# A change to a kernel

A Trainium2 kernel in raw Bass. Each change is traced through the code before it is run; then its result is given, and at the end why.

## The inputs

From the reference program:

~~~python
kernel_name = 'mk_adaln_attn_ffn_d2_seqx_r8_88fc5b'
~~~

The reference program's inputs, by name, type and shape:

~~~text
x: float32 [32, 32, 128]
itok_B_0_8: int32 [32]
itok_B_2_61: int32 [32]
itok_B_0_2: int32 [32]
L0_cond_W1: float32 [10, 128, 32]
L0_cond_b1: float32 [10, 32]
L0_cond_W2: float32 [10, 32, 128]
L0_cond_b2: float32 [10, 128]
L0_cond_gamma: float32 [10, 128]
L0_cond_beta: float32 [10, 128]
L0_attn_Wq: float32 [128, 128]
L0_attn_bq: float32 [128]
L0_attn_Wk: float32 [128, 128]
L0_attn_bk: float32 [128]
L0_attn_Wv: float32 [128, 128]
L0_attn_bv: float32 [128]
L0_attn_Wo: float32 [128, 128]
L0_attn_bo: float32 [128]
L0_cond2_weight: float32 [64, 128, 128]
L0_cond2_bias: float32 [64, 128]
L0_ffn_W1: float32 [128, 512]
L0_ffn_b1: float32 [512]
L0_ffn_A1: float32 [3, 128, 8]
L0_ffn_B1: float32 [3, 8, 512]
L0_ffn_R1: float32 [128, 3]
L0_ffn_W2: float32 [512, 128]
L0_ffn_b2: float32 [128]
L0_ffn_A2: float32 [3, 512, 8]
L0_ffn_B2: float32 [3, 8, 128]
L0_ffn_R2: float32 [512, 3]
L1_cond_expert_wi: float32 [4, 128, 512]
L1_cond_expert_wo: float32 [4, 512, 128]
L1_cond_share_wi: float32 [3, 128, 512]
L1_cond_share_wo: float32 [3, 512, 128]
L1_cond_gate_vecs: float32 [3, 4]
L1_cond_gate_w1: float32 [512, 128]
L1_cond_gate_w2: float32 [128, 4]
L1_attn_Wq: float32 [8, 128, 128]
L1_attn_bq: float32 [8, 128]
L1_attn_Wk: float32 [8, 128, 128]
L1_attn_bk: float32 [8, 128]
L1_attn_Wv: float32 [8, 128, 128]
L1_attn_bv: float32 [8, 128]
L1_attn_Wo: float32 [8, 128, 128]
L1_attn_bo: float32 [8, 128]
L1_attn_ln1_s: float32 [8, 128]
L1_attn_ln1_b: float32 [8, 128]
L1_attn_W1: float32 [8, 128, 512]
L1_attn_b1: float32 [8, 512]
L1_attn_W2: float32 [8, 512, 128]
L1_attn_b2: float32 [8, 128]
L1_attn_ln2_s: float32 [8, 128]
L1_attn_ln2_b: float32 [8, 128]
L1_cond2_wi: float32 [5, 128, 512]
L1_cond2_wo: float32 [5, 512, 128]
L1_cond2_swi: float32 [2, 128, 512]
L1_cond2_swo: float32 [2, 512, 128]
L1_cond2_g1: float32 [384, 128]
L1_cond2_g2: float32 [128, 3]
L1_ffn_q_node_w: float32 [15, 128]
L1_ffn_q_node_b: float32 [15]
L1_ffn_q_w1: float32 [16, 128, 64]
L1_ffn_q_b1: float32 [16, 64]
L1_ffn_q_w2: float32 [16, 64, 128]
L1_ffn_q_b2: float32 [16, 128]
L1_ffn_k_node_w: float32 [15, 128]
L1_ffn_k_node_b: float32 [15]
L1_ffn_k_w1: float32 [16, 128, 64]
L1_ffn_k_b1: float32 [16, 64]
L1_ffn_k_w2: float32 [16, 64, 128]
L1_ffn_k_b2: float32 [16, 128]
L1_ffn_v_node_w: float32 [15, 128]
L1_ffn_v_node_b: float32 [15]
L1_ffn_v_w1: float32 [16, 128, 64]
L1_ffn_v_b1: float32 [16, 64]
L1_ffn_v_w2: float32 [16, 64, 128]
L1_ffn_v_b2: float32 [16, 128]
~~~

## The kernel

This version passes the check below. Parts that the changes do not touch are left out, as marked.

~~~python
from contextlib import ExitStack
import numpy as np
import concourse.bass as bass
from concourse import mybir
F32 = mybir.dt.float32
BF16 = mybir.dt.bfloat16
F32R = mybir.dt.float32r
I32 = mybir.dt.int32
ALU = mybir.AluOpType
ACT = mybir.ActivationFunctionType
AX_X = mybir.AxisListType.X
P = 128
B, S, D = 32, 32, 128
HALVES = (0, 1)
HB = B // 2
HT = HB * S
TILES = HT // P
# ... lines 18 to 20 left out
HEADS, HD = 16, 8
QUAD = 32
HPQ = QUAD // HD
HG = HEADS // HPQ
GB = 4
NG = HB // GB
CATS = 64
FF = 512
FC = FF // P
ME, MR = 3, 8
MER = ME * MR
L1E, L1S = 4, 3
TYPES = 3
L2S = 2
LAYERS = 8
TREES, LEAVES, LEAFW = 3, 16, 64
NODES = LEAVES - 1
# ... lines 38 to 41 left out
LV = 7 + FC
V_BQ, V_BK, V_BV, V_S1, V_B1, V_S2, V_B2, V_FF = range(8)
R_LEAF = LV * LAYERS
# ... lines 45 to 57 stand in the diff
    k[:, K_IOTA] = p
    for c in range(LCH):
# ... lines 60 to 70 left out
    for h in range(HEADS):
        ang = np.concatenate([h * inv, h * inv])
        for d in range(HD):
            row = h * HD + d
            rot[row, row] = np.cos(ang[d])
            rot[row, row + 1 if d % 2 == 0 else row - 1] = -np.sin(ang[d]) if d % 2 == 0 else np.sin(ang[d])
    k[:, K_ROPEQ:K_ROPEQ + P] = rot.T / np.sqrt(HD)
# ... lines 78 to 93 stand in the diff
        self.eng, self.sem, self.n, self.base = eng, sem, 0, None
    def step(self, ins):
        ins.then_inc(self.sem, 1)
        self.n += 1
    def sync(self):
        self.eng.wait_ge(self.sem, self.n if self.base is None else self.base + self.n)
    def link(self, ins):
        self.step(ins)
        self.sync()
# ... lines 103 to 109 left out
def network(nc, I, konst, out):
    ctx = ExitStack()
    with ctx:
        def sb(name, shape, dt=F32):
            return ctx.enter_context(nc.sbuf_tensor(name, shape, dt))
        kc = sb("kc", [P, K_END])
        ident, rope_q, rope_k = (kc[:, k:k + P] for k in (K_IDENT, K_ROPEQ, K_ROPEK))
        vmask = kc[:, K_VMASK:K_VMASK + P]
        rows0 = sb("rows0", [R_END0, P])
        cols0 = sb("cols0", [P, R_END0])
        rows = sb("rows", [P, P])
        cols = sb("cols", [P, P])
        ids = sb("ids", [P, 3, B], I32)
        idf = sb("idf", [P, 3, B])
        ones = sb("ones", [1, P])
# ... lines 125 to 130 left out
        type_mask = sb("type_mask", [P, TYPES, B])
# ... lines 132 to 147 left out
        NE1 = L1S + L1E
        gate1 = sb("gate1", [P, L1S + 1, D])
        gate2 = sb("gate2", [P, L1S + 1])
        gate1b = sb("gate1b", [P, L2S + 1, D])
        gate2b = sb("gate2b", [P, L2S + 1])
        gvec = sb("gvec", [TYPES, 3, L1E])
        gred = sb("gred", [TYPES, 4])
        type_coef = sb("type_coef", [P, L1E, B])
        wl = [sb(f"wl{s}", [P, 4 * D + 2 * FF]) for s in range(2)]
        vl = [sb(f"vl{s}", [P, LV]) for s in range(2)]
        bias3 = sb("bias3", [3, 2 * LAYERS, D], BF16)
# ... lines 159 to 166 stand in the diff
        xt = [sb(f"xt{n}", [P, 2, TILES, D]) for n in range(2)]
        cf = sb("cf", [P, 2, HT])
# ... lines 169 to 174 left out
        small = sb("small", [P, 2, 64])
        small2 = sb("small2", [P, 2, 64])
# ... lines 177 to 187 stand in the diff
            def sb_once(name, shape):
                return once.enter_context(nc.sbuf_tensor(name, shape, F32))
            big = sb_once("big", [P, B * D])
# ... lines 191 to 193 left out
            arena = sb_once("arena", [P, NE1, 2, FF])
# ... lines 195 to 210 left out
        ps = [ctx.enter_context(nc.psum_tensor(f"ps{h}", [P, BANKS, HT], F32)) for h in HALVES]
# ... lines 212 to 215 left out
        S_ = Sems()
        names = """ld_rb p_rb p_own ld_const ld_ids ld_x ld_rows0 ld_rows ld_a1 ld_a ld_b ld_cat ld_c ld_d ld_gv ld_e ld_f0 ld_f1 ld_g ld_h st_out
            dve k_mem p_mm p_mmc p_keyb p_hot
            p_gw
# ... lines 220 to 230 stand in the diff
        def w_tree(t):
            w = tree_v[:, :] if t == 2 else big[:, t * 2 * LFC * P:(t + 1) * 2 * LFC * P]
            return w.rearrange("p (a c n) -> p a c n", a=2, c=LFC)
        def tok(h, i):
            return slice(i * P, (i + 1) * P)
        def z(h, n, k=1):
            return Z[h][:, n, :] if k == 1 else Z[h][:, n:n + k, :]
        def by_batch(ap):
            return ap.rearrange("p (b s) -> p b s", s=S)
        def row_part(n):
            return row_parts[:, n * 2 * LAYERS * D:(n + 1) * 2 * LAYERS * D]
        def spread(ap, n):
            return ap.unsqueeze(len(ap.shape)).to_broadcast([*ap.shape, n])
# ... lines 244 to 247 left out
        def norm_count(l, h, n):
            first = isinstance(l, int) and l == 0
            last = isinstance(l, int) and l == LAYERS - 1
# ... lines 251 to 271 left out
        def _(sp):
            def load(dst, src, sem):
# ... lines 274 to 280 stand in the diff
                load(ids[:, n, :], row(name).to_broadcast([P, B]), "ld_ids")
            sp.wait_ge(S_["k_mem"], 3)
# ... lines 283 to 330 left out
            load(w2f[:, :, :], I["L0_ffn_W2"].rearrange("(c p) n -> p c n", p=P), "ld_d")
            def load_ffns(wi, wo, n, at, sem):
                load(arena[:, at:at + n, 0, :], I[wi][0:n].rearrange("e d f -> d e f"), sem)
# ... lines 334 to 341 stand in the diff
                one = bass.ds(l, 1)
                for n, q in enumerate("qkvo"):
# ... lines 344 to 354 left out
            sp.wait_ge(S_["p_mmc"], PREP["cols"])
            for s in range(2):
                load_layer(s, s)
# ... lines 358 to 377 stand in the diff
                    load_layer(it * 2 + (2 + s), s)
            for h in HALVES:
                sp.wait_ge(S_["h_fin"], h + 1)
# ... lines 381 to 384 left out
        def _(pool):
# ... lines 386 to 388 left out
            nc.gpsimd.memset(ones[:, :], 1.0).then_inc(S_["k_mem"], 1)
# ... lines 390 to 400 left out
            for n in range(2 * NG):
# ... lines 402 to 406 left out
                src = cf[:, h][:, g * GB * S:(g + 1) * GB * S].rearrange("p (b s) -> p b s", s=S)
# ... lines 408 to 413 left out
            def split_weights(k, ffns):
                for f in ffns:
                    if f >= 2:
                        pool.wait_ge(S_[k + "_acc"], 2 * (f - 1))
                    split(arena[:, f].rearrange("p a n -> p (a n)"), lambda part: w_part(f, part), k + "_w")
            pool.wait_ge(S_["b_ctx"], 2)
            pool.wait_ge(S_["ld_e"], 16 * (4 + L1S + L1E))
# ... lines 421 to 429 left out
            last = LAYERS - 1
            for h, n in ((1, 0), (0, 1)):
                root(norm_count(last, h, n) + 2, h)
            pool.wait_ge(S_["ld_g"], 16 * (4 + L2S + TYPES))
# ... lines 434 to 440 stand in the diff
                pool.wait_ge(S_["g_out"], h + 1)
                split(cf[:, h], lambda part: (xn_r, xf_r)[part][:, h], "h_xl")
        @block.scalar
        def _(act):
            def copy(dst, src, sem):
                nc.scalar.activation(dst, src, ACT.Copy).then_inc(S_[sem], 1)
            def linear(dst, src, bias, scale=1.0):
                return nc.scalar.activation(dst, src, ACT.Identity, bias=bias, scale=scale)
            for h in HALVES:
                act.wait_ge(S_["x_tr"], h + 1)
                copy(xf[:, h], ps[h][:, 3, :], "x_f")
            act.wait_ge(S_["p_mm"], PREP["cols0"])
            copy(cols0[:, :], ps[0][:, 0, 0:R_END0], "p_mmc")
            for c in range(LCH):
                m = min(P, LANGS * ADIM - c * P)
                for h in HALVES:
                    act.wait_ge(S_["a_hid"], 2 * c + h + 1)
                    nc.scalar.activation(z(h, c)[0:m, :], ps[h][0:m, c, :], ACT.Relu,
                                         bias=cols0[0:m, R_ADAPT + c:R_ADAPT + c + 1]).then_inc(S_["a_relu"], 1)
            act.wait_ge(S_["p_mm"], PREP["watt"])
            copy(w_att[:, :, :].rearrange("p a n -> p (a n)"), ps[1][:, 0, :], "p_mmc")
            act.wait_ge(S_["p_mm"], PREP["rope"])
            copy(rope_bias[:, :], ps[0][:, 1, 0:2], "p_mmc")
            act.wait_ge(S_["p_mm"], PREP["bat"])
            copy(batch_cols[:, :, :].rearrange("p a b -> p (a b)"), ps[0][:, 2, 0:3 * B], "p_mmc")
            act.wait_ge(S_["p_mm"], PREP["cols"])
# ... lines 467 to 489 left out
            def mixture(r):
                for h in HALVES:
                    act.wait_ge(S_["d_z"], 2 * (2 * r + h) + 1)
                    nc.scalar.activation(logit[:, h], logit[:, h], ACT.Exp).then_inc(S_["d_e"], 1)
# ... lines 494 to 498 left out
            nc.scalar.activation(gvec[:, 1, :], gvec[:, 1, :], ACT.Exp, scale=10.0,
                                 accum_out=gred[:, 1:2]).then_inc(S_["p_gw"], 1)
            for c in range(FC):
                for h in HALVES:
                    act.wait_ge(S_["d_hid"], 2 * c + h + 1)
                    nc.scalar.activation(z(h, c), ps[h][:, c % 3, :], ACT.Relu).then_inc(S_["d_relu"], 1)
            mixture(1)
            act.wait_ge(S_["p_mm"], PREP["coef"])
            copy(type_coef[:, :, :].rearrange("p e b -> p (e b)"), ps[0][:, 2, 0:L1E * B], "p_mmc")
            for h in HALVES:
# ... lines 509 to 533 stand in the diff
            def feature_maps(l, h, s):
                nc.scalar.preload_act_table_set("natural_log_exp_and_others")
                for bank, bias, dst, sem in ((2, V_BK, 6, "f_k"), (0, V_BQ, 4, "f_q")):
                    act.wait_ge(S_[sem], l * 2 + (h + 1))
                    nc.scalar.activation(z(h, dst), ps[h][:, bank, :], ACT.Exp, bias=col(bias, s)).then_inc(S_["f_exp"], 1)
# ... lines 539 to 541 left out
            def ratio(l, h):
# ... lines 543 to 546 left out
                nc.scalar.activation(z(h, 10), z(h, 10), ACT.Exp, scale=-1.0).then_inc(S_["f_ratio"], 1)
# ... lines 548 to 550 left out
            def affine(l, h, s):
                act.wait_ge(S_["f_tr"], norm_count(l, h, 0))
                linear(cf[:, h], ps[h][:, 1, :], col(V_B1, s), col(V_S1, s)).then_inc(S_["f_x"], 1)
            def gelu_h(l, h, s, chunks):
                for c in chunks:
                    act.wait_ge(S_["f_w1"], l * (2 * FC) + (h * FC + c + 1))
                    nc.scalar.activation(z(h, c), ps[h][:, FFN_BANK[c], :], ACT.Gelu_apprx_tanh,
                                         bias=col(V_FF + c, s)).then_inc(S_["f_h"], 1)
# ... lines 559 to 584 left out
            last = LAYERS - 1
            segment(last, 1, 1, last, 0, 1)
# ... lines 587 to 604 stand in the diff
                    act.wait_ge(S_["h_hid"], 2 * n + h + 1)
                    if n >= 3:
# ... lines 607 to 614 stand in the diff
                        act.wait_ge(S_["h_acc"], 2 * g + h + 1)
                        copy(z(h, g), ps[h][:, 2 + g % 2, :], "h_accc")
            for h in HALVES:
                act.wait_ge(S_["h_sub"], h + 1)
                nc.scalar.activation(z(h, 3)[:, 0:HT // 4], z(h, 3)[:, 0:HT // 4], ACT.Exp,
                                     scale=float(1.0 / np.sqrt(D))).then_inc(S_["h_exp"], 1)
        @block.vector
        def _(dve):
# ... lines 623 to 625 left out
            dve.wait_ge(S_["ld_const"], 16)
# ... lines 627 to 631 left out
            V.tensor_scalar(cat_hot[:, :], idf[:, 1, :], iota, None, ALU.is_equal).then_inc(S_["p_hot"], 1)
            V.tensor_scalar(type_hot[:, :], idf[:, 2, :], iota, None, ALU.is_equal).then_inc(S_["p_hot"], 1)
# ... lines 634 to 699 left out
            def scores(n):
                h, g = n % 2, n // 2
                dve.wait_ge(S_["b_sc"], n + 1)
                sc = ps[h][:, (3, 0)[g % 2], :]
# ... lines 704 to 728 left out
            def mixture(r):
                zr = [ps[h][:, (1, 0)[r], :].rearrange("p (i k) -> p i k", i=TILES) for h in HALVES]
                for h in HALVES:
# ... lines 732 to 742 left out
                    V.tensor_tensor(zg[:, h, :, 0:MER].rearrange("p i (e r) -> p i e r", e=ME),
                                    zr[h][:, :, 0:MER].rearrange("p i (e r) -> p i e r", e=ME),
                                    spread(logit[:, h], MR), ALU.mult).then_inc(S_["d_z"], 1)
# ... lines 746 to 749 left out
            V.tensor_scalar(gvec[:, 1, :], gvec[:, 0, :], gred[:, 0:1], None, ALU.subtract).then_inc(S_["p_gw"], 1)
# ... lines 751 to 754 left out
            V.tensor_copy(gwide[:, :, :], spread(gvec[:, 2, :], P)).then_inc(S_["p_gw"], 1)
# ... lines 756 to 758 left out
                residual(h, ps[h][:, 1, :], xt[1], xt[0], "d_res")
            def x_rest(k, copied, bank):
# ... lines 761 to 812 stand in the diff
                ksum, kv = small[:, h, 0:HB], small[:, h, HB:2 * HB]
                dve.wait_ge(S_["f_exp"], l * 4 + (2 * h + 1))
                own.link(V.tensor_scalar(z(h, 6), z(h, 6), 1.0, 1.0, ALU.min, ALU.subtract))
# ... lines 816 to 863 left out
            lead = own.n
# ... lines 865 to 872 left out
            last = LAYERS - 1
# ... lines 874 to 876 left out
            norm_scale(last, 1, 1)
            affine(last, 1, 1)
            for h in HALVES:
# ... lines 880 to 897 stand in the diff
                    dve.wait_ge(S_["h_lbc"], 2 * t + h + 1)
                    dve.wait_ge(S_["h_relu"], 2 * n + h + 1)
                    V.scalar_tensor_tensor(z(h, 8 + n % 3), z(h, 12 + t), kc[:, K_LEAF + c:K_LEAF + c + 1], z(h, 4 + n % 3),
                                           ALU.is_equal, ALU.mult).then_inc(S_["h_mask"], 1)
            for h in HALVES:
                own.step(V.memset(z(h, 12), 0.0))
            for h in HALVES:
                dve.wait_ge(S_["h_s"], h + 1)
                sc = grouped(ps[h][:, 0, 0:TILES * S])
                own.link(V.tensor_reduce(small[:, h, 0:TILES], sc, AX_X, ALU.max))
                V.tensor_tensor(grouped(z(h, 3)[:, 0:TILES * S]), sc, spread(small[:, h, 0:TILES], S), ALU.subtract
                                ).then_inc(S_["h_sub"], 1)
            for h in HALVES:
                dve.wait_ge(S_["h_exp"], h + 1)
# ... lines 912 to 926 left out
        def _(pe):
            T = nc.tensor
            def turn(dst, srcs, sem, n=P, m=P):
                for i, s in enumerate(srcs):
                    ins = T.transpose(dst[:, i * P:(i + 1) * P], s, ident)
                ins.then_inc(S_[sem], 1)
            def keep_warm(n, bank):
                for _ in range(n):
                    T.matmul(bank, filler[:, :].to_broadcast([P, P]), filler[:, :].to_broadcast([P, HT]), start=True, stop=True)
# ... lines 936 to 968 left out
            for h in HALVES:
                pe.wait_ge(S_["a_mask"], 2 * (LCH - 1) + h + 1)
                for i in range(TILES):
                    dst = ps[h][:, 3, tok(h, i)]
# ... lines 973 to 1010 left out
            def context(n):
# ... lines 1012 to 1014 left out
                for b in range(GB):
                    for q in range(HG):
                        r = slice(q * QUAD, (q + 1) * QUAD)
                        at = (b * HG + q) * S
# ... lines 1019 to 1030 left out
            for h in HALVES:
                pe.wait_ge(S_["b_ctxc"], h + 1)
                for i in range(TILES):
                    dst = ps[h][:, 2, tok(h, i)]
# ... lines 1035 to 1060 left out
            for c in range(FC):
                for h in HALVES:
# ... lines 1063 to 1066 left out
                    dst = ps[h][:, c % 3, :]
# ... lines 1068 to 1070 left out
            for h in HALVES:
                pe.wait_ge(S_["d_relu"], 2 * (FC - 1) + h + 1)
# ... lines 1073 to 1078 left out
            for h in HALVES:
                pe.wait_ge(S_["d_ztc"], 2 + h + 1)
                for i in range(TILES):
                    dst = ps[h][:, 1, tok(h, i)]
# ... lines 1083 to 1087 left out
            for e in range(L1E):
                ins = T.matmul(ps[0][:, 2, e * B:(e + 1) * B], gwide[:, e, :], type_hot[0:TYPES, :], start=True, stop=True)
            ins.then_inc(S_["p_mm"], 1)
# ... lines 1091 to 1098 stand in the diff
                        pe.wait_ge(S_[k + "_w"], f + 1)
                    for h in HALVES:
# ... lines 1101 to 1108 left out
                def output(n):
                    f, c = items[n]
# ... lines 1111 to 1120 stand in the diff
                        if c == FC - 1:
                            ins.then_inc(S_[k + "_acc"], 1)
# ... lines 1123 to 1154 stand in the diff
                turn(ps[h][:, 3, :], [cf[:, h][:, tok(h, i)] for i in range(TILES)], "f_ft")
            def project(l, h, s, n):
                T.matmul(ps[h][:, (0, 2, 1)[n], :], wl[s][:, n * D:(n + 1) * D], cf[:, h], start=True, stop=True
# ... lines 1158 to 1169 left out
            def turns(l, h, n):
# ... lines 1171 to 1236 left out
            last = LAYERS - 1
# ... lines 1238 to 1242 left out
            ffn_in(last, 1, 1, (2, 3))
            turns_back(last, 1, 0)
            turns_back(last, 0, 1)
# ... lines 1246 to 1284 stand in the diff
                    for m, (a, b) in enumerate(CROSS):
                        ins = T.matmul(ps[h][:, n % 2, :], tree_part(t, a)[:, c * P:(c + 1) * P], (xn_r, xf_r)[b][:, h],
                                       start=(m == 0), stop=(m == 2))
                    ins.then_inc(S_["h_hid"], 1)
            def leaf_output(n):
                t, c = divmod(n, LFC)
                r = slice(t * QUAD, t * QUAD + LEAVES)
                for h in HALVES:
# ... lines 1293 to 1300 stand in the diff
                    hm = z(h, 8 + n % 3)
                    if t < 2:
                        ins = T.matmul(bank, w_tree(t)[:, 1, c, :], hm, start=(c == 0), stop=False)
# ... lines 1304 to 1313 left out
                    if c == LFC - 1:
                        ins.then_inc(S_["h_acc"], 1)
# ... lines 1316 to 1323 stand in the diff
                pe.wait_ge(S_["h_accc"], 2 + h + 1)
                for b in range(HB):
# ... lines 1326 to 1329 left out
                ins.then_inc(S_["h_s"], 1)
            for h in HALVES:
                pe.wait_ge(S_["h_pt"], h + 1)
                pe.wait_ge(S_["h_accc"], 4 + h + 1)
# ... lines 1334 to 1336 left out
                ins.then_inc(S_["h_o"], 1)
def kernel(**inputs):
# ... lines 1339 to 1348 left out
    konst = nc.dram_tensor("shape_constants", k.shape, F32, kind="ExternalInput").ap()
# ... lines 1350 to 1353 left out
~~~

## The check

Each version is built for the chip and then run in the instruction-level simulator with its race detector on. The run must end, and the outputs must be finite and agree with the reference within bounds. A version can fail by a data race, a semaphore race, a deadlock, NaN or inf, wrong values, a read of memory that it has not written, or a refusal by the build. The simulator fills memory that was never written with NaN and refuses most reads of bytes that still belong to an earlier tile.

## Change 1, to the kernel above

~~~diff
--- before.py
+++ after.py
@@ -45,13 +45,12 @@
 R_ADAPT = 0
 R_L0Q, R_L0K, R_L0V = LCH, LCH + 1, LCH + 2
 R_END0 = R_L0V + 1
-PREP = {"cols0": 1, "watt": 2, "rope": 3, "bat": 4, "cols": 5, "coef": 6, "node": 7, "path": 8}
+PREP = {"cols0": 1, "watt": 2, "rope": 3, "bat": 4, "cols": 5, "coef": 6, "node": 7}
 CROSS = ((0, 0), (0, 1), (1, 0))
 FFN_BANK = (0, 2, 1, 0)
 K_IOTA, K_LANG, K_HEAD, K_LEAF, K_SLOT, K_BAND = 0, 1, 4, 8, 16, 18
 K_IDENT, K_ROPEQ, K_ROPEK, K_VMASK = 32, 32 + P, 32 + 2 * P, 32 + 3 * P
-K_GOAL, K_PATH = 32 + 4 * P, 33 + 4 * P
-K_END = K_PATH + TREES * QUAD
+K_END = 32 + 4 * P
 def shape_constants():
     k = np.zeros((P, K_END), np.float32)
     p = np.arange(P)
@@ -78,16 +77,6 @@
     k[:, K_ROPEK:K_ROPEK + P] = rot.T
     for f in range(P):
         k[:, K_VMASK + f] = p // QUAD == (f % QUAD) // HD
-    k[:, K_GOAL] = LEAVES
-    depth = LEAVES.bit_length() - 1
-    for t in range(TREES):
-        for leaf in range(LEAVES):
-            turns = [leaf >> (depth - 1 - n) & 1 for n in range(depth)]
-            node = 0
-            for right in turns:
-                k[t * LEAVES + node, K_PATH + t * QUAD + leaf] = 1.0 if right else -1.0
-                node = 2 * node + 1 + right
-            k[t * QUAD + leaf, K_GOAL] = sum(turns)
     return k
 class Chain:
     def __init__(self, eng, sem):
@@ -159,8 +148,7 @@
         rl = [sb(f"rl{s}", [3, 2, D], BF16) for s in range(2)]
         node_rows = sb("node_rows", [TREES * LEAVES, D])
         node_t = sb("node_t", [P, TREES * LEAVES])
-        node_bias = sb("node_bias", [TREES * LEAVES, 1])
-        path = sb("path", [TREES * LEAVES, TREES * QUAD], BF16)
+        node_bias = sb("node_bias", [1, TREES * LEAVES])
         leaf_b2 = sb("leaf_b2", [TREES * QUAD, D])
         leaf_val = sb("leaf_val", [P, P], BF16)
         filler = sb("filler", [P, 1], BF16)
@@ -177,11 +165,17 @@
         logit = sb("logit", [P, 2, TILES, ME])
         zg = sb("zg", [P, 2, TILES, QUAD])
         zgt = sb("zgt", [QUAD, 2, HT])
-        gsm = sb("gsm", [HB, 2, 16])
-        gwb = sb("gwb", [HB, 2, 4, P])
-        gcol = sb("gcol", [P, 2, 4, HB])
-        grel = sb("grel", [P, 2, HB])
-        dec = sb("dec", [TREES * LEAVES, 2, HT], BF16)
+        gx = sb("gx", [P, B])
+        gh = sb("gh", [P, FC * B])
+        gy = sb("gy", [P, B])
+        grel = sb("grel", [P, B])
+        gate2w = sb("gate2w", [P, 4, P])
+        gsm = sb("gsm", [P, 3, B])
+        gexp = sb("gexp", [P, 4, B])
+        gcol = sb("gcol", [P, 4, B])
+        dec = sb("dec", [P, 2, TILES * TREES, LEAVES])
+        reach = sb("reach", [P, 2, TILES * TREES, 16])
+        sel = sb("sel", [P, 2, TILES, TREES, QUAD])
         selt = sb("selt", [TREES * QUAD, 2, HT])
         selb = sb("selb", [TREES * QUAD, 2, HT], BF16)
         with ExitStack() as once:
@@ -220,11 +214,11 @@
             x_tr x_f a_hid a_relu a_mask a_out a_tr a_cond var rstd xn
             b_qk b_k b_rep b_qe b_vr b_vx b_sc b_sub b_exp b_pt b_ctx b_ctxc b_out b_res b_tr b_xf
             c_mm c_out d_r1 d_z d_e d_zt d_ztc d_hid d_relu d_r2 d_out d_res d_tr d_xf
-            e_xl e_w e_hid e_hi e_lo e_acc e_accc e_accd e_sum e_g1 e_g1c e_g2 e_ge e_gw e_gb e_gbc e_out
+            e_xl e_w e_hid e_hi e_lo e_acc e_accc e_accd e_gx e_p1 e_p1c e_p2 e_p2c e_sum e_g1 e_g1c e_g2 e_gw e_gl e_ge e_out
             f_q f_k f_v f_vb f_exp f_ln f_den f_ratio f_u f_o f_og f_tr f_x f_y f_ft f_w1 f_h f_w2 f_w2g
             g_res g_tr g_xf
-            g_xl g_w g_hid g_hi g_lo g_acc g_accc g_accd g_sum g_g1 g_g1c g_g2 g_ge g_gw g_gb g_gbc g_out
-            ld_n h_w h_xl h_sc h_dec h_cnt h_stc h_stb h_lb h_lbc h_hid h_relu h_mask h_acc h_accc h_s h_sub h_exp h_pt h_o h_fin"""
+            g_xl g_w g_hid g_hi g_lo g_acc g_accc g_accd g_gx g_p1 g_p1c g_p2 g_p2c g_sum g_g1 g_g1c g_g2 g_gw g_gl g_ge g_out
+            h_w h_xl h_sc h_sel h_st h_stc h_stb h_lb h_lbc h_hid h_relu h_mask h_acc h_accc h_s h_sub h_exp h_pt h_o h_fin"""
         for n in names.split():
             S_[n]
         block = ctx.enter_context(nc.Block())
@@ -274,7 +268,7 @@
                 sp.dma_start(dst, src).then_inc(S_[sem], 16)
             def row(name):
                 return I[name].rearrange("(a n) -> a n", a=1)
-            load(kc[:, 0:K_GOAL], konst[:, 0:K_GOAL], "ld_const")
+            load(kc[:, :], konst, "ld_const")
             load(xt[0][:, :, :, :].rearrange("p h i d -> p (h i) d"),
                  I["x"].rearrange("b s d -> (b s) d").rearrange("(n p) d -> p n d", p=P), "ld_x")
             for n, name in enumerate(("itok_B_0_8", "itok_B_2_61", "itok_B_0_2")):
@@ -334,8 +328,8 @@
                 for e in range(n):
                     load(arena[:, at + e, 1, :].rearrange("p (c n) -> p c n", c=FC),
                          I[wo][e].rearrange("(c p) n -> p c n", p=P), sem)
-            load_ffns("L1_cond_share_wi", "L1_cond_share_wo", L1S, 0, "ld_e")
-            load_ffns("L1_cond_expert_wi", "L1_cond_expert_wo", L1E, L1S, "ld_e")
+            load_ffns("L1_cond_expert_wi", "L1_cond_expert_wo", L1E, 0, "ld_e")
+            load_ffns("L1_cond_share_wi", "L1_cond_share_wo", L1S, L1E, "ld_e")
             load(gate1[:, :, :], I["L1_cond_gate_w1"].rearrange("(c p) n -> p c n", p=P), "ld_e")
             load(gate2[:, :], I["L1_cond_gate_w2"], "ld_e")
             def load_layer(l, s):
@@ -358,20 +352,18 @@
             load(gate1b[:, :, :], I["L1_cond2_g1"].rearrange("(c p) n -> p c n", p=P), "ld_g")
             load(gate2b[:, :], I["L1_cond2_g2"], "ld_g")
             sp.wait_ge(S_["dve"], 2)
-            load(kc[:, K_GOAL:K_END], konst[:, K_GOAL:K_END], "ld_n")
             for t, q in enumerate("qkv"):
-                load(node_rows[t * LEAVES:t * LEAVES + NODES, :], I[f"L1_ffn_{q}_node_w"], "ld_n")
-                load(node_bias[t * LEAVES:t * LEAVES + NODES, 0:1],
-                     I[f"L1_ffn_{q}_node_b"].rearrange("(n a) -> n a", a=1), "ld_n")
-                load(leaf_b2[t * QUAD:t * QUAD + LEAVES, :], I[f"L1_ffn_{q}_b2"], "ld_n")
+                load(node_rows[t * LEAVES:t * LEAVES + NODES, :], I[f"L1_ffn_{q}_node_w"], "ld_h")
+                load(node_bias[0:1, t * LEAVES:t * LEAVES + NODES], row(f"L1_ffn_{q}_node_b"), "ld_h")
+                load(leaf_b2[t * QUAD:t * QUAD + LEAVES, :], I[f"L1_ffn_{q}_b2"], "ld_h")
             sp.wait_ge(S_["c_mm"], 2)
             for t, q in enumerate("qkv"):
                 load(w_tree(t)[:, 0].rearrange("p c (a n) -> p (c a) n", a=P // LEAFW),
                      I[f"L1_ffn_{q}_w1"].rearrange("l d n -> d l n"), "ld_h")
                 load(w_tree(t)[:, 1], I[f"L1_ffn_{q}_w2"].rearrange("(c a) n d -> (a n) c d", a=P // LEAFW), "ld_h")
             sp.wait_ge(S_["e_acc"], 2 * NE1)
-            load_ffns("L1_cond2_swi", "L1_cond2_swo", L2S, 0, "ld_g")
-            load_ffns("L1_cond2_wi", "L1_cond2_wo", TYPES, L2S, "ld_g")
+            load_ffns("L1_cond2_wi", "L1_cond2_wo", TYPES, 0, "ld_g")
+            load_ffns("L1_cond2_swi", "L1_cond2_swo", L2S, TYPES, "ld_g")
             with sp.Fori(0, LAYERS // 2 - 1) as it:
                 for s in range(2):
                     sp.wait_ge(S_["f_y"], it * 4 + (2 * s + 2))
@@ -434,7 +426,7 @@
             split_weights("g", range(1))
             root(norm_count(last, 1, 1) + 2, 1)
             split_weights("g", range(1, L2S + TYPES))
-            pool.wait_ge(S_["ld_h"], 16 * 2 * TREES)
+            pool.wait_ge(S_["ld_h"], 16 * 15)
             for t in range(TREES):
                 split(w_tree(t)[:, 0].rearrange("p c n -> p (c n)"), lambda part: tree_part(t, part), "h_w")
             for h in HALVES:
@@ -509,25 +501,28 @@
                 act.wait_ge(S_["d_tr"], h + 1)
                 copy(x_part(h, 0), ps[h][:, 3, :], "d_xf")
             def experts(k, n_ffns, shares):
+                lead, last = n_ffns - shares, n_ffns - 1
                 for n, (f, c) in enumerate(ffn_items(n_ffns)):
+                    if (f, c) == (last, 2):
+                        act.wait_ge(S_[k + "_g1"], 1)
+                        nc.scalar.activation(grel[:, :], ps[0][:, 3, 0:B], ACT.Relu).then_inc(S_[k + "_g1c"], 1)
                     for h in HALVES:
                         act.wait_ge(S_[k + "_hid"], 2 * n + h + 1)
                         nc.scalar.activation(hidden_part(h, n, 0), ps[h][:, n % 2, :], ACT.Relu).then_inc(S_[k + "_hi"], 1)
-                    if c == 0 and 0 < f <= shares:
+                    if n == 1:
+                        act.wait_ge(S_[k + "_p1"], 1)
+                        nc.scalar.activation(gh[:, :], ps[0][:, 3, 0:FC * B], ACT.Relu).then_inc(S_[k + "_p1c"], 1)
+                    if n == 3:
+                        act.wait_ge(S_[k + "_p2"], 1)
+                        copy(gy[:, :], ps[0][:, 3, FC * B - B:FC * B], k + "_p2c")
+                    if (f, c) == (last, 2):
+                        act.wait_ge(S_[k + "_gl"], 1)
+                        nc.scalar.activation(gexp[:, 0:shares + 1, :], gexp[:, 0:shares + 1, :], ACT.Exp
+                                             ).then_inc(S_[k + "_ge"], 1)
+                    if c == 0 and f > lead:
                         for h in HALVES:
                             act.wait_ge(S_[k + "_acc"], 2 * (f - 1) + h + 1)
-                            copy(z(h, f - 1), ps[h][:, 2 + (f - 1) % 2, :], k + "_accc")
-                for h in HALVES:
-                    act.wait_ge(S_[k + "_g1"], h + 1)
-                    nc.scalar.activation(grel[:, h], ps[h][:, 0, 0:HB], ACT.Relu).then_inc(S_[k + "_g1c"], 1)
-                for h in HALVES:
-                    act.wait_ge(S_[k + "_g2"], 2 * h + 2)
-                    nc.scalar.activation(gsm[:, h, 4:5 + shares], ps[h][0:HB, 1, 0:shares + 1], ACT.Exp,
-                                         bias=gsm[:, h, 8:9], accum_out=gsm[:, h, 9:10]).then_inc(S_[k + "_ge"], 1)
-                for h in HALVES:
-                    act.wait_ge(S_[k + "_gb"], h + 1)
-                    copy(gcol[:, h, 0:shares + 1, :].rearrange("p a b -> p (a b)"),
-                         ps[h][:, 2, 0:(shares + 1) * HB], k + "_gbc")
+                            copy(z(h, f - 1 - lead), ps[h][:, 2 + (f - 1) % 2, :], k + "_accc")
             experts("e", NE1, L1S)
             def col(r, s):
                 return vl[s][:, r:r + 1]
@@ -587,18 +582,20 @@
             affine(last, 1, 1)
             gelu_h(last, 1, 1, range(FC))
             gelu_f(last, 1)
-            act.wait_ge(S_["p_mm"], PREP["node"])
-            copy(node_t[:, :], ps[0][:, 0, 0:TREES * LEAVES], "p_mmc")
-            act.wait_ge(S_["ld_n"], 16 * (1 + 3 * TREES))
-            copy(path[:, :], kc[0:TREES * LEAVES, K_PATH:K_END], "p_mmc")
+            nc.scalar.preload_act_table_set("natural_log_exp_and_others")
             for h in HALVES:
                 act.wait_ge(S_["g_tr"], h + 1)
                 copy(x_part(h, 0), ps[h][:, 2, :], "g_xf")
             experts("g", L2S + TYPES, L2S)
-            def leaf_number(t):
+            act.wait_ge(S_["p_mm"], PREP["node"])
+            copy(node_t[:, :], ps[1][:, 1, 0:TREES * LEAVES], "p_mmc")
+            for h in HALVES:
+                act.wait_ge(S_["h_st"], h + 1)
+                copy(selt[:, h], ps[h][0:TREES * QUAD, 3, :], "h_stc")
+            for t in range(TREES):
                 for h in HALVES:
                     act.wait_ge(S_["h_lb"], 2 * t + h + 1)
-                    copy(z(h, 12 + t), ps[h][:, 3, :], "h_lbc")
+                    copy(z(h, 12 + t), ps[h][:, t, :], "h_lbc")
             for n in range(TREES * LFC):
                 t, c = divmod(n, LFC)
                 for h in HALVES:
@@ -607,8 +604,6 @@
                         act.wait_ge(S_["h_mask"], 2 * (n - 3) + h + 1)
                     nc.scalar.activation(z(h, 4 + n % 3), ps[h][:, n % 2, :], ACT.Relu,
                                          bias=cols[:, R_LEAF + n:R_LEAF + n + 1]).then_inc(S_["h_relu"], 1)
-                if n < TREES:
-                    leaf_number(n)
                 if n % LFC == 1 and t > 0 or n == TREES * LFC - 1:
                     g = t if n == TREES * LFC - 1 else t - 1
                     for h in HALVES:
@@ -761,52 +756,67 @@
                 for h in HALVES:
                     dve.wait_ge(S_[copied], h + 1)
                     V.tensor_tensor(x_part(h, 1), ps[h][:, bank, :], x_part(h, 0), ALU.subtract).then_inc(S_[k + "_xl"], 1)
+                for h in HALVES:
+                    V.tensor_copy(gx[:, h * HB:(h + 1) * HB], by_batch(ps[h][:, bank, :])[:, :, 0]).then_inc(S_[k + "_gx"], 1)
             x_rest("e", "d_xf", 3)
-            def experts(k, n_ffns, shares, coef):
+            def experts(k, n_ffns, shares, coef, second):
+                lead, last, m = n_ffns - shares, n_ffns - 1, shares + 1
                 def weigh(e):
                     for h in HALVES:
-                        total, g = z(h, shares), shares + e
+                        total = z(h, shares)
                         product = total if e == 0 else yt[:, h].rearrange("p i d -> p (i d)")
-                        dve.wait_ge(S_[k + "_acc"], 2 * g + h + 1)
-                        V.tensor_tensor(by_batch(product), by_batch(ps[h][:, 2 + g % 2, :]),
+                        dve.wait_ge(S_[k + "_acc"], 2 * e + h + 1)
+                        V.tensor_tensor(by_batch(product), by_batch(ps[h][:, 2 + e % 2, :]),
                                         spread(coef[:, e, h * HB:(h + 1) * HB], S), ALU.mult).then_inc(S_[k + "_accd"], 1)
                         if e > 0:
                             dve.wait_ge(S_[k + "_accd"], 2 * e + h + 1)
                             ins = V.tensor_tensor(total, total, product, ALU.add)
-                            if g == n_ffns - 1:
+                            if e == lead - 1:
                                 ins.then_inc(S_[k + "_sum"], 1)
                             else:
                                 own.step(ins)
                     own.sync()
+                def gates():
+                    logits = ps[0][:, 3, B:B + m * B].rearrange("p (j b) -> p j b", j=m)
+                    ge = gexp[:, 0:m, :]
+                    dve.wait_ge(S_[k + "_g2"], 1)
+                    own.link(V.tensor_reduce(gsm[:, 0, :], logits.rearrange("p j b -> p b j"), AX_X, ALU.max))
+                    V.tensor_tensor(ge, logits, gsm[:, 0:1, :].to_broadcast([P, m, B]), ALU.subtract
+                                    ).then_inc(S_[k + "_gl"], 1)
+                    dve.wait_ge(S_[k + "_ge"], 1)
+                    own.link(V.tensor_reduce(gsm[:, 1, :], ge.rearrange("p j b -> p b j"), AX_X, ALU.add))
+                    own.link(V.reciprocal(gsm[:, 2, :], gsm[:, 1, :]))
+                    own.link(V.tensor_tensor(gcol[:, 0:m, :], ge, gsm[:, 2:3, :].to_broadcast([P, m, B]), ALU.mult))
+                def gate(h, j):
+                    return spread(gcol[:, j, h * HB:(h + 1) * HB], S)
+                def gated(h):
+                    for j in range(m - 1):
+                        g = shares if j == 0 else j - 1
+                        own.step(V.tensor_tensor(by_batch(z(h, g)), by_batch(z(h, g)), gate(h, j), ALU.mult))
+                    own.sync()
+                    for j in range(1, m - 1):
+                        own.link(V.tensor_tensor(z(h, shares), z(h, shares), z(h, j - 1), ALU.add))
                 for n, (f, c) in enumerate(ffn_items(n_ffns)):
                     for h in HALVES:
                         dve.wait_ge(S_[k + "_hi"], 2 * n + h + 1)
                         V.scalar_tensor_tensor(hidden_part(h, n, 1), ps[h][:, n % 2, :], 0.0, hidden_part(h, n, 0),
                                                ALU.max, ALU.subtract).then_inc(S_[k + "_lo"], 1)
-                    if c == 0 and f > shares:
-                        weigh(f - 1 - shares)
-                weigh(n_ffns - 1 - shares)
-                m = shares + 1
-                for h in HALVES:
-                    dve.wait_ge(S_[k + "_g2"], 2 * h + 1)
-                    V.tensor_reduce(gsm[:, h, 8:9], ps[h][0:HB, 1, 0:m], AX_X, ALU.max, negate=True
-                                    ).then_inc(S_[k + "_g2"], 1)
-                for h in HALVES:
-                    dve.wait_ge(S_[k + "_ge"], h + 1)
-                    own.link(V.reciprocal(gsm[:, h, 10:11], gsm[:, h, 9:10]))
-                    own.link(V.tensor_scalar(gsm[:, h, 0:m], gsm[:, h, 4:4 + m], gsm[:, h, 10:11], None, ALU.mult))
-                    V.tensor_copy(gwb[:, h, 0:m, :], spread(gsm[:, h, 0:m], P)).then_inc(S_[k + "_gw"], 1)
-                for h in HALVES:
-                    dve.wait_ge(S_[k + "_gbc"], h + 1)
-                    for j in range(m):
-                        g = shares if j == 0 else j - 1
-                        own.step(V.tensor_tensor(by_batch(z(h, g)), by_batch(z(h, g)), spread(gcol[:, h, j, :], S), ALU.mult))
-                    own.sync()
-                    for j in range(1, m - 1):
-                        own.link(V.tensor_tensor(z(h, 0), z(h, 0), z(h, j), ALU.add))
-                    V.tensor_tensor(cf[:, h], z(h, 0), z(h, m - 1), ALU.add).then_inc(S_[k + "_out"], 1)
+                    if n == 0:
+                        V.tensor_copy(gate2w[:, 0:m, :], spread(second[:, 0:m], P)).then_inc(S_[k + "_gw"], 1)
+                    if c == 0 and 0 < f <= lead:
+                        weigh(f - 1)
+                    if (f, c) == (last, 2):
+                        gates()
+                for h in HALVES:
+                    gated(h)
+                for h in HALVES:
+                    dve.wait_ge(S_[k + "_acc"], 2 * last + h + 1)
+                    own.link(V.tensor_tensor(by_batch(z(h, shares - 1)), by_batch(ps[h][:, 2 + last % 2, :]), gate(h, shares),
+                                             ALU.mult))
+                    V.tensor_tensor(cf[:, h], z(h, shares), z(h, shares - 1), ALU.add).then_inc(S_[k + "_out"], 1)
             dve.wait_ge(S_["p_mmc"], PREP["coef"])
-            experts("e", NE1, L1S, type_coef)
+            dve.wait_ge(S_["ld_e"], 16 * (4 + L1S + L1E))
+            experts("e", NE1, L1S, type_coef, gate2)
             def col(r, s):
                 return vl[s][:, r:r + 1]
             def keys(l, h, s):
@@ -880,18 +890,36 @@
                 dve.wait_ge(S_["f_ft"], norm_count(last, h, 1) + 2)
                 residual(h, ps[h][:, 3, :], xt[0], xt[1], "g_res")
             x_rest("g", "g_xf", 2)
-            experts("g", L2S + TYPES, L2S, type_mask)
+            dve.wait_ge(S_["ld_g"], 16 * (4 + L2S + TYPES))
+            experts("g", L2S + TYPES, L2S, type_mask, gate2b)
+            own.step(V.memset(sel[:, :, :, :, :], 0.0))
             for h in HALVES:
                 dve.wait_ge(S_["h_sc"], h + 1)
-                V.tensor_scalar(dec[:, h], ps[h][0:TREES * LEAVES, 3, :], node_bias[:, 0:1], 0.0, ALU.add, ALU.is_ge
-                                ).then_inc(S_["h_dec"], 1)
-            for h in HALVES:
-                dve.wait_ge(S_["h_cnt"], h + 1)
-                V.tensor_scalar(selb[:, h], ps[h][0:TREES * QUAD, 2, :], kc[0:TREES * QUAD, K_GOAL:K_GOAL + 1], None,
-                                ALU.is_equal).then_inc(S_["h_stb"], 1)
-            for h in HALVES:
-                dve.wait_ge(S_["h_stb"], h + 1)
-                V.tensor_copy(selt[:, h], selb[:, h]).then_inc(S_["h_stc"], 1)
+                sc = ps[h][:, 0, 0:TILES * 64].rearrange("p (i k) -> p i k", i=TILES)[:, :, 0:TREES * LEAVES]
+                d = dec[:, h]
+                own.link(V.tensor_scalar(d.rearrange("p (i t) k -> p i (t k)", i=TILES), sc, 0.0, None, ALU.is_ge))
+                r = reach[:, h]
+                own.step(V.tensor_copy(r[:, :, 1], d[:, :, 0]))
+                own.link(V.tensor_scalar(r[:, :, 0], d[:, :, 0], -1.0, 1.0, ALU.mult, ALU.add))
+                at, new, first = 0, 2, 1
+                while first < NODES:
+                    k = first + 1
+                    src = r[:, :, at:at + k]
+                    if 2 * k == LEAVES:
+                        dst = sel[:, h].rearrange("p i t k -> p (i t) k")[:, :, 0:LEAVES]
+                    else:
+                        dst = r[:, :, new:new + 2 * k]
+                    pair = dst.rearrange("p n (k two) -> p n k two", two=2)
+                    own.link(V.tensor_tensor(pair[:, :, :, 1], src, d[:, :, first:first + k], ALU.mult))
+                    ins = V.tensor_tensor(pair[:, :, :, 0], src, pair[:, :, :, 1], ALU.subtract)
+                    if 2 * k == LEAVES:
+                        ins.then_inc(S_["h_sel"], 1)
+                    else:
+                        own.link(ins)
+                    at, new, first = new, new + 2 * k, first + k
+            for h in HALVES:
+                dve.wait_ge(S_["h_stc"], h + 1)
+                V.tensor_copy(selb[:, h], selt[:, h]).then_inc(S_["h_stb"], 1)
             for n in range(TREES * LFC):
                 t, c = divmod(n, LFC)
                 for h in HALVES:
@@ -1091,8 +1119,38 @@
             for h in HALVES:
                 pe.wait_ge(S_["d_res"], h + 1)
                 turn(ps[h][:, 3, :], [xt[0][:, h, i, :] for i in range(TILES)], "d_tr")
-            def experts(k, n_ffns, shares, g1, g2):
+            def experts(k, n_ffns, shares, g1):
                 items = ffn_items(n_ffns)
+                lead, last = n_ffns - shares, n_ffns - 1
+                def first_hidden():
+                    pe.wait_ge(S_[k + "_gx"], 2)
+                    for c in range(FC):
+                        ins = T.matmul(ps[0][:, 3, c * B:(c + 1) * B], arena[:, last, 0, c * P:(c + 1) * P], gx[:, :],
+                                       start=True, stop=True)
+                    ins.then_inc(S_[k + "_p1"], 1)
+                def first_output():
+                    pe.wait_ge(S_[k + "_p1c"], 1)
+                    for c in range(FC):
+                        ins = T.matmul(ps[0][:, 3, FC * B - B:FC * B], arena[:, last, 1, c * P:(c + 1) * P],
+                                       gh[:, c * B:(c + 1) * B], start=(c == 0), stop=(c == FC - 1))
+                    ins.then_inc(S_[k + "_p2"], 1)
+                def gate_hidden():
+                    pe.wait_ge(S_[k + "_sum"], 2)
+                    pe.wait_ge(S_[k + "_accc"], 2 * (shares - 1))
+                    pe.wait_ge(S_[k + "_p2c"], 1)
+                    for h in HALVES:
+                        at = slice(h * HB, (h + 1) * HB)
+                        for j in range(shares + 1):
+                            g = shares if j == 0 else j - 1
+                            y = gy[:, at] if j == shares else by_batch(z(h, g))[:, :, 0]
+                            ins = T.matmul(ps[0][:, 3, at], g1[:, j, :], y, start=(j == 0), stop=(j == shares))
+                    ins.then_inc(S_[k + "_g1"], 1)
+                def gate_logits():
+                    pe.wait_ge(S_[k + "_g1c"], 1)
+                    pe.wait_ge(S_[k + "_gw"], 1)
+                    for j in range(shares + 1):
+                        ins = T.matmul(ps[0][:, 3, (j + 1) * B:(j + 2) * B], gate2w[:, j, :], grel[:, :], start=True, stop=True)
+                    ins.then_inc(S_[k + "_g2"], 1)
                 def hidden(n):
                     f, c = items[n]
                     if c == 0:
@@ -1111,10 +1169,10 @@
                     for h in HALVES:
                         pe.wait_ge(S_[k + "_lo"], 2 * n + h + 1)
                         if c == 0 and f >= 2:
-                            if f - 2 < shares:
-                                pe.wait_ge(S_[k + "_accc"], 2 * (f - 2) + h + 1)
+                            if f - 2 < lead:
+                                pe.wait_ge(S_[k + "_accd"], 2 * (f - 2) + h + 1)
                             else:
-                                pe.wait_ge(S_[k + "_accd"], 2 * (f - 2 - shares) + h + 1)
+                                pe.wait_ge(S_[k + "_accc"], 2 * (f - 2 - lead) + h + 1)
                         for m, (a, b) in enumerate(CROSS):
                             ins = T.matmul(ps[h][:, 2 + f % 2, :], w_part(f, a)[:, FF + c * P:FF + (c + 1) * P],
                                            hidden_part(h, n, b), start=(c == 0 and m == 0), stop=(c == FC - 1 and m == 2))
@@ -1123,32 +1181,21 @@
                 for n in range(len(items) + 1):
                     if n < len(items):
                         hidden(n)
+                    if n == 1:
+                        first_hidden()
+                    if n == 3:
+                        first_output()
+                    if n == len(items) - 2:
+                        gate_logits()
                     if n >= 1:
+                        if n == 5:
+                            pe.wait_ge(S_[k + "_p2c"], 1)
                         output(n - 1)
-                for h in HALVES:
-                    pe.wait_ge(S_[k + "_accc"], 2 * (shares - 1) + h + 1)
-                    pe.wait_ge(S_[k + "_sum"], h + 1)
-                    for j in range(shares + 1):
-                        g = shares if j == 0 else j - 1
-                        ins = T.matmul(ps[h][:, 0, 0:HB], g1[:, j, :], by_batch(z(h, g))[:, :, 0],
-                                       start=(j == 0), stop=(j == shares))
-                    ins.then_inc(S_[k + "_g1"], 1)
-                for h in HALVES:
-                    pe.wait_ge(S_[k + "_g1c"], h + 1)
-                    if h == 1:
-                        pe.wait_ge(S_[k + "_g2"], 2)
-                    T.matmul(ps[h][0:HB, 1, 0:shares + 1], grel[:, h], g2[:, :], start=True, stop=True
-                             ).then_inc(S_[k + "_g2"], 1)
-                keep_warm(6, ps[0][:, 3, :])
-                for h in HALVES:
-                    pe.wait_ge(S_[k + "_gw"], h + 1)
-                    for j in range(shares + 1):
-                        ins = T.matmul(ps[h][:, 2, j * HB:(j + 1) * HB], gwb[:, h, j, :], ident[0:HB, 0:HB],
-                                       start=True, stop=True)
-                    ins.then_inc(S_[k + "_gb"], 1)
+                    if n == len(items) - 3:
+                        gate_hidden()
             pe.wait_ge(S_["ld_e"], 16 * (4 + L1S + L1E))
             pe.wait_ge(S_["p_mmc"], PREP["coef"])
-            experts("e", NE1, L1S, gate1, gate2)
+            experts("e", NE1, L1S, gate1)
             for h in HALVES:
                 keep_warm(12, ps[0][:, 1, :])
                 pe.wait_ge(S_["e_out"], h + 1)
@@ -1246,39 +1293,42 @@
             ffn_out(last, 1, 1, (0, 1, 2, 3))
             turns(last, 1, 1)
             turns_back(last, 1, 1)
-            pe.wait_ge(S_["ld_n"], 16 * (1 + 3 * TREES))
-            T.transpose(ps[0][:, 0, 0:TREES * LEAVES], node_rows[:, :], ident[0:TREES * LEAVES, 0:TREES * LEAVES]
-                        ).then_inc(S_["p_mm"], 1)
             for h in HALVES:
                 pe.wait_ge(S_["g_res"], h + 1)
                 turn(ps[h][:, 2, :], [xt[1][:, h, i, :] for i in range(TILES)], "g_tr")
             pe.wait_ge(S_["ld_g"], 16 * (4 + L2S + TYPES))
-            pe.wait_ge(S_["p_mmc"], PREP["path"])
-            experts("g", L2S + TYPES, L2S, gate1b, gate2b)
-            pe.wait_ge(S_["ld_h"], 16 * 2 * TREES)
+            experts("g", L2S + TYPES, L2S, gate1b)
+            pe.wait_ge(S_["ld_h"], 16 * 15)
+            pe.wait_ge(S_["g_out"], 1)
+            T.transpose(ps[1][:, 1, 0:TREES * LEAVES], node_rows[:, :], ident[0:TREES * LEAVES, 0:TREES * LEAVES]
+                        ).then_inc(S_["p_mm"], 1)
+            pe.wait_ge(S_["p_mmc"], PREP["node"])
             keep_warm(8, ps[0][:, 1, :])
             for h in HALVES:
                 pe.wait_ge(S_["g_out"], h + 1)
-                T.matmul(ps[h][0:TREES * LEAVES, 3, :], node_t[:, :], cf[:, h], start=True, stop=True
-                         ).then_inc(S_["h_sc"], 1)
-            for h in HALVES:
-                pe.wait_ge(S_["h_dec"], h + 1)
-                T.matmul(ps[h][0:TREES * QUAD, 2, :], path[:, :], dec[:, h], start=True, stop=True
-                         ).then_inc(S_["h_cnt"], 1)
-            def leaf_number(t):
+                for i in range(TILES):
+                    dst = ps[h][:, 0, i * 64:i * 64 + TREES * LEAVES]
+                    T.matmul(dst, cf[:, h][:, tok(h, i)], node_t[:, :], start=True, stop=False)
+                    ins = T.matmul(dst, ones[:, :], node_bias[:, :], start=False, stop=True)
+                ins.then_inc(S_["h_sc"], 1)
+            keep_warm(16, ps[0][:, 1, :])
+            for h in HALVES:
+                pe.wait_ge(S_["h_sel"], h + 1)
+                turn(ps[h][0:TREES * QUAD, 3, :],
+                     [sel[:, h, i].rearrange("p t k -> p (t k)") for i in range(TILES)], "h_st")
+            for t in range(TREES):
                 r = slice(t * QUAD, t * QUAD + LEAVES)
                 for h in HALVES:
-                    if t == 0:
-                        pe.wait_ge(S_["h_stb"], h + 1)
-                    else:
-                        pe.wait_ge(S_["h_lbc"], 2 * (t - 1) + h + 1)
-                    T.matmul(ps[h][:, 3, :], leaf_val[r, :], selb[r, h], start=True, stop=True).then_inc(S_["h_lb"], 1)
+                    pe.wait_ge(S_["h_stb"], h + 1)
+                    T.matmul(ps[h][:, t, :], leaf_val[r, :], selb[r, h], start=True, stop=True).then_inc(S_["h_lb"], 1)
             def leaf_hidden(n):
                 t, c = divmod(n, LFC)
                 if c == 0:
                     pe.wait_ge(S_["h_w"], t + 1)
                 for h in HALVES:
-                    if n >= 2:
+                    if n < 2:
+                        pe.wait_ge(S_["h_lbc"], 2 * TREES - 1 + h)
+                    else:
                         pe.wait_ge(S_["h_relu"], 2 * (n - 2) + h + 1)
                     if n == 0:
                         pe.wait_ge(S_["h_xl"], h + 1)
@@ -1293,8 +1343,6 @@
                     bank = ps[h][:, 2 + t % 2, :]
                     if c == 0:
                         pe.wait_ge(S_["h_stc"], h + 1)
-                        if t == 1:
-                            pe.wait_ge(S_["h_lbc"], 2 * (TREES - 1) + h + 1)
                         if t == 2:
                             pe.wait_ge(S_["h_accc"], h + 1)
                     pe.wait_ge(S_["h_mask"], 2 * n + h + 1)
@@ -1316,8 +1364,6 @@
             for n in range(TREES * LFC + 1):
                 if n < TREES * LFC:
                     leaf_hidden(n)
-                if n < TREES:
-                    leaf_number(n)
                 if n >= 1:
                     leaf_output(n - 1)
             for h in HALVES:
~~~

### Trace

1. The diff, in order.
- PREP loses "path"; kc shrinks to 32+4P columns; the path constants go.
- node_bias becomes [1,48]; path goes; gx, gh, gy, gate2w, gexp, reach and sel are new; gsm, gcol, grel and dec change shape.
- Semaphores `_gx _p1 _p1c _p2 _p2c _gl`, h_sel, h_st come; `_gb _gbc`, ld_n, h_dec, h_cnt go.
- Loads: kc whole; expert FFNs before shares in arena; tree loads move to ld_h, waited at 16*15.
- Scalar, vector and tensor `experts` are rewritten: the last share's token-0 row goes through ps[0] bank 3, and the gate is computed before the last FFN ends.
- Tree routing moves from a path matmul to a product tree on VectorE; leaf numbers go to banks 0, 1, 2.

2. DMA counts. ld_h: 3 trees × 3 loads, then 3 × 2, so 15 × 16. ld_e: (1+4)+(1+3)+2 = 11 = 4+3+4. ld_g: (1+3)+(1+2)+2 = 9 = 4+2+3. All waits are for the full totals. The kc load fits its new width.

3. Is ps[0] bank 3 free for `first_hidden`? In "e", x_rest reads bank 3, and the PE waits `_gx` for 2; the gx copies are the last DVE reads, and DVE had already waited for the scalar copy d_xf. In "g", x sits in bank 2 and bank 3 was last read by residual, which g_res covers. In "g", output(0) writes bank 2 at n=1, after first_hidden's `_gx` wait. The matmuls fill columns 0:128. The arena bytes for `last` are covered by the ld_e/ld_g wait before `experts`. Closed.

4. First token row, n=1 to 5. Act at n=1 does hi(1), waits p1, writes gh, p1c. PE at n=3 waits p1c and accumulates into columns 96:128; those were read by the gh activation, so p1c orders it. Act at n=3 waits p2, copies gy, p2c. output(4), the first f=1 write to bank 3, comes at n=5 behind `if n == 5: pe.wait_ge(p2c, 1)`. No wait points backwards.

5. Middle trip, f=5 in "e" (lead 4, shares 3). DVE weighs f-1 at c==0 for f=1..4; weigh(3) runs at n=16 and raises `_sum` twice. PE output f=5 waits `_accd` 2*3+h+1 (f-2=3<lead); f=6 waits `_accc` 2*0+h+1. Act copies f=4 at n=20 into z 0 and f=5 at n=24 into z 1. accd counts are two per expert, matching DVE's own wait 2e+h+1. In "g", lead is 3, f=3 copies at n=16 into z 0.

6. Gate timing, "e", 28 items. gate_hidden runs at the end of n=25 and waits sum 2, accc 4, p2c 1. Accc 4 is raised by Act at n=24, which needs acc of f=5 from output(23), issued at n=24. Bank 3 was last used by f=5, copied by then; last=6 uses bank 2. In "g", last=4 also uses bank 2, and accc 2 covers f=3. Act waits `_g1` before hi(26); PE raises it at n=25 before hidden(26). gate_logits at n=26 follows hidden(26), waits g1c, writes columns 32:160 while grel's read of 0:32 is done. DVE gates runs after lo(26), raises gl; Act, after hi(26), waits gl and raises ge. PE's output(25) needs only lo(25). No cycle.

7. Could two gate groups in one bank lose sums? The skill on PSUM says a `first_mm` clears bits over the whole bank, not data. The h=0 group finishes before h=1 starts, and the logits are single matmuls. Nothing accumulates across a clear. Closed.

8. Values. j=0 takes z(h,shares), the expert sum; j=1.. takes z(h,0).., and j=shares takes gy, matching `gated` and the final product with gate j=shares. gate2w broadcasts the second gate over output columns, so logits sit on every partition and softmax over j is elementwise. The final product overwrites z(h,shares-1), which holds no share. DVE's reads of z 0/1 are ordered after Act by accc → g1 → g1c → g2. Each in-engine read has `link`, `sync` or another wait, which the skill on VectorE asks for since the per-op DRAIN is no fence.

9. Bank 1 after experts. keep_warm and the node transpose write bank 1 after output of the last item, which waited lo of both halves. Act copies node_t and PE waits p_mmc 7, PREP's new count; coef was 6.

10. Scores. dst is 48 columns at i*64 of bank 0; ones [1,128] against node_bias [1,48] adds the bias. ld_h covers node_bias. Whether its entry 15 of each tree is cleared lies in lines left out; that column lands in dec 15, which step 11 shows unread.

11. Product tree. first=1,k=2: src 0:2, dst 2:6, d 1:3. first=3,k=4: src 2:6, dst 6:14, d 3:7. first=7,k=8: src 6:14, dst sel 0:16, d 7:15. Then first=15 stops. Reach needs 14 of 16. Right child at odd place for score ≥ 0 matches the removed path bits. The unlinked sel memset is covered by the next `link`, which waits for the running count. h_sel comes after the linked odd half.

12. Transposes and leaf numbers. sel tile [128,96] turns into ps[h][0:96, 3]; four tiles fill 512. Bank 3 readers (logits on DVE, accc) precede g_out. Act copies selt, DVE makes selb, PE waits h_stb and writes banks 0, 1, 2: bank 0's reader dec precedes stb on DVE, bank 2's reader precedes g_out, and bank 1's node_t copy is waited. leaf_hidden n<2 waits h_lbc 5+h: t2h0 is the fifth, t2h1 the sixth. leaf_output t=1 reuses bank 3, read only by the h_stc copy, waited at c==0. The removed lbc wait for t=1 is thus replaced.

13. Space and operands. Growth is about 3 KiB per partition against removed gwb, path and old dec; the total cannot be formed. No DVE instruction takes two PSUM inputs. The printed names come to some 160 semaphores.

14. Weighing. No printed line leaves a race, cycle or wrong index. The riskiest new access is the reuse of ps[0] bank 3 by token row and gate amid FFN outputs, closed by `p2c` at n=5 and by `_accc` 2*(shares-1) in gate_hidden. The remaining doubt is space and unprinted memsets. The forecast is a pass.

Verdict before the run: it passes the check (chance of passing: 80 in 100).

### Result

The version passed the check. It also gave the right result on a Trainium2 chip.

## Why change 1 passed

A near version failed with a data race:

~~~text
PsumBankConflict: PSUM bank conflict (core 0): DVE READ(ps0) and the earlier Activation READ(ps0) both use PSUM bank 3, partitions 0-31, and nothing orders them: the earlier instruction is Activation instruction #86 and engine DVE is only synchronized with Activation instructions through #84.
Prior Instruction I-606 : ACT Activation out=[dt.float32@gx_set:[[32, 128], [1, 16]]] in=[dt.float32@ps0_set+1536:[[2048, 128], [32, 16]], 0, 1, 0] func=ActivationFunctionType.Copy  update:S[e_gx]++1
[cut]
~~~

From that version to this one:

~~~diff
--- before.py
+++ after.py
@@ -439,8 +439,4 @@
             def linear(dst, src, bias, scale=1.0):
                 return nc.scalar.activation(dst, src, ACT.Identity, bias=bias, scale=scale)
-            def first_tokens(k, bank):
-                for h in HALVES:
-                    nc.scalar.activation(gx[:, h * HB:(h + 1) * HB], by_batch(ps[h][:, bank, :])[:, :, 0], ACT.Copy
-                                         ).then_inc(S_[k + "_gx"], 1)
             for h in HALVES:
                 act.wait_ge(S_["x_tr"], h + 1)
@@ -505,5 +501,4 @@
                 act.wait_ge(S_["d_tr"], h + 1)
                 copy(x_part(h, 0), ps[h][:, 3, :], "d_xf")
-            first_tokens("e", 3)
             def experts(k, n_ffns, shares):
                 lead, last = n_ffns - shares, n_ffns - 1
@@ -592,5 +587,4 @@
                 act.wait_ge(S_["g_tr"], h + 1)
                 copy(x_part(h, 0), ps[h][:, 2, :], "g_xf")
-            first_tokens("g", 2)
             experts("g", L2S + TYPES, L2S)
             act.wait_ge(S_["p_mm"], PREP["node"])
@@ -763,4 +757,6 @@
                     dve.wait_ge(S_[copied], h + 1)
                     V.tensor_tensor(x_part(h, 1), ps[h][:, bank, :], x_part(h, 0), ALU.subtract).then_inc(S_[k + "_xl"], 1)
+                for h in HALVES:
+                    V.tensor_copy(gx[:, h * HB:(h + 1) * HB], by_batch(ps[h][:, bank, :])[:, :, 0]).then_inc(S_[k + "_gx"], 1)
             x_rest("e", "d_xf", 3)
             def experts(k, n_ffns, shares, coef, second):
~~~

The place at risk is the new read of the first tokens out of bank 3, the bank that `x_rest` also reads. Here VectorE does both: after `dve.wait_ge(S_[copied], h + 1)` come the subtract and then `V.tensor_copy(gx[...])`. ScalarE's `d_xf` copy is therefore finished before either VectorE read. ScalarE's next read of that bank, into `gh`, waits `_p1`, and TensorE raises that only after `pe.wait_ge(S_[k + "_gx"], 2)`.

The near version did the `gx` read on ScalarE in `first_tokens`, after the `d_xf` copies. The message names it: ScalarE instruction #86, I-606, input `ps0_set+1536` (3 × 512, so bank 3), output `gx_set`. VectorE was synchronized only through #84, likely the half-0 `d_xf` copy, the increment its subtract waits for. The VectorE read is not identified; likely it is that subtract. `_gx` was waited on by TensorE, not VectorE.

The rule comes from the message and from the Trainium skill's PSUM page: two engines on one bank and quadrant conflict, reads against reads included. In "g" the same pattern sat in bank 2; no run shows that pair.

The trace in hindsight. The forecast was right. Step 3 decided it: it places the `gx` copies on VectorE, after the `d_xf` wait, and closes the TensorE write with `_gx` at 2. Step 4 closes the later `gh` and `gy` reads.

One count is off. Step 13, "some 160 semaphores": the printed names come to 153. Its "about 3 KiB" holds: 10688 new bytes less 7496 removed is 3192 bytes.

Step 10 left node entry 15 to unprinted lines, though step 11 rightly shows dec 15 unread; step 13 could not form the space total. The pass settles that the kernel fits and that no unwritten read is refused.

To carry over. When a change adds a read of a PSUM bank that another engine also reads, check that a wait orders the two readers, not only the writer against each; putting the new read on the engine that already waits for the other one does this.
